# A change to a kernel

A Trainium2 kernel in Tile. Each change is traced through the code before it is run; then its result is given, and at the end why.

## The inputs

From the reference program:

~~~python
kernel_name = 'mk_prb_d2_jaxref_r4_85ad11'
~~~

The reference program's inputs, by name, type and shape:

~~~text
L0_attn_encodings: float32 [8, 1024, 256]
L0_attn_attn_W: float32 [256, 768]
L0_attn_attn_b: float32 [768]
L0_attn_out_W: float32 [256, 256]
L0_attn_out_b: float32 [256]
L0_ffn_router_w: float32 [256, 8]
L0_ffn_router_b: float32 [8]
L0_ffn_expert_w: float32 [8, 256, 256]
L0_ffn_expert_b: float32 [8, 256]
L1_attn_W1: float32 [512, 256]
L1_attn_b1: float32 [512]
L1_attn_W2: float32 [256, 512]
L1_attn_b2: float32 [256]
L1_attn_Wq: float32 [256, 256]
L1_attn_Wk: float32 [256, 256]
L1_attn_Wv: float32 [256, 256]
L1_attn_Wo: float32 [256, 256]
L1_ffn_W_exp: float32 [256, 1024]
L1_ffn_b_exp: float32 [1024]
L1_ffn_up_weights: float32 [10, 512, 2, 2]
L1_ffn_up_bias: float32 [1024]
L1_ffn_down_weights: float32 [10, 512, 2, 2]
L1_ffn_W_con: float32 [1024, 256]
L1_ffn_b_con: float32 [256]
L1_ffn_down_bias: float32 [256]
~~~

## The kernel

This version passes the check below. Parts that the changes do not touch are left out, as marked.

~~~python
import itertools
from collections import deque
from contextlib import ExitStack
import concourse.bass as bass
import concourse.tile as tile
from concourse import mybir
from concourse._compat import with_exitstack
F32 = mybir.dt.float32
F32R = mybir.dt.float32r
BF16 = mybir.dt.bfloat16
I32 = mybir.dt.int32
AF = mybir.ActivationFunctionType
# ... lines 13 to 17 left out
NTOK = 1024
D = 256
P = 128
NT = NTOK // P
NTT = NB * NT
NH = 16
NE = 8
NX = NTT + NE - 1
DH = 1024
NST = 10
LN_EPS = 1e-5
EPS = 1e-6
# ... lines 30 to 36 stand in the diff
EARLY = (1, 2)
GO = 64
PARTS = 3
IDLE = 1
DEFER = (2, 2)
# ... lines 42 to 48 left out
C_ID, C_NEG, C_TRI, C_TRU, C_CLAMP, C_CNT, C_DESC, C_ETA, C_P, C_IOTA, C_END = (
    0, 128, 256, 385, 513, 521, 649, 657, 659, 660, 660 + NX,
)
def chunks(src):
    return src.rearrange("(c p) f -> p c f", p=P)
@with_exitstack
def two_layers(ctx: ExitStack, tc: tile.TileContext, a: dict, out: bass.AP):
    nc = tc.nc
    PE, DVE, ACT, POOL, SP = nc.tensor, nc.vector, nc.scalar, nc.gpsimd, nc.sync
    const = ctx.enter_context(tc.tile_pool(name="const", bufs=1, reuse_waits="tile"))
    small = ctx.enter_context(tc.tile_pool(name="small", bufs=2, reuse_waits="tile"))
    dram = ctx.enter_context(tc.tile_pool(name="dram", bufs=1, space=DRAM))
    def load(pool, name, shape, src):
        t = pool.tile(shape, F32, tag=name, name=name)
        SP.dma_start(t, src)
        return t
    cst = load(const, "cst", [P, C_END], a["consts"])
# ... lines 66 to 72 stand in the diff
    iota = cst[:, C_IOTA : C_IOTA + NX]
    identb = const.tile([P, P], BF16, tag="identb", name="identb")
    DVE.tensor_copy(identb, ident)
    negmask = const.tile([P, 512], F32, tag="negmask", name="negmask")
    POOL.memset(negmask[:, : 512 - P], 0.0)
    POOL.tensor_copy(negmask[:, 512 - P :], cst[:, C_NEG : C_NEG + P])
    ones = const.tile([P, P], F32, tag="ones", name="ones")
    POOL.memset(ones, 1.0)
    half = const.tile([P, NT], F32, tag="half", name="half")
    POOL.memset(half, 0.5)
    nhalf = const.tile([P, NT], F32, tag="nhalf", name="nhalf")
    POOL.memset(nhalf, -0.5)
    masked = const.tile([P, 1], F32, tag="masked", name="masked")
    POOL.memset(masked, MASKED)
# ... lines 87 to 89 left out
    where = const.tile([P, NX], I32, tag="where", name="where")
    stack0 = [const.tile([P, 4, NTOK], BF16, tag=f"{k}0", name=f"{k}0") for k in "qk"]
    psum = ctx.enter_context(tc.tile_pool(name="psum", bufs=1, space=PSUM))
    roles, turns = {}, {}
    def assign(**to):
        for role, banks in to.items():
            roles[role], turns[role] = banks, itertools.cycle(banks)
    def bank(name, role="ms", shape=(P, 512), dt=F32):
        return psum.tile(list(shape), dt, tag=f"bank{next(turns[role])}", name=name)
    def any_bank(name):
        return bank(name, "any")
    def wide():
        assign(mx=(0, 1, 2), sc=(3, 4, 5), av=(6,), ms=(7,), any=(0, 3, 7, 4, 1, 6, 5, 2))
    def spill(name, shape, dt=F32):
        return [dram.tile(shape, dt, tag=f"{name}{b}", name=f"{name}{b}") for b in range(NB)]
# ... lines 105 to 113 stand in the diff
    y2_d = spill("y2", [P, NT, D])
    sorted_d = dram.tile([NX * P, D], F32, tag="sorted", name="sorted")
    mixed_d = dram.tile([NX * P, D], F32, tag="mixed", name="mixed")
    ew_d = dram.tile([NE * P, 4 * D], F32, tag="ew", name="ew")
    we_d = dram.tile([P, 2, 2 * DH], F32, tag="we", name="we")
    wc_d = dram.tile([2, DH, D], F32, tag="wc", name="wc")
    def split(src, hi, lo):
        ACT.copy(hi, src)
        DVE.tensor_tensor(lo, src, hi.bitcast(F32), ALU.subtract)
    def pair(pool, shape, tag, name, bufs=None):
        kw = {} if bufs is None else {"bufs": bufs}
        return tuple(
            pool.tile(shape, F32R, tag=tag + s, name=name + s, **kw) for s in ("_h", "_l")
        )
    def weight(pool, stage, name, shape, src):
        if stage is None:
            with tc.tile_pool(name=f"st_{name}", bufs=2, reuse_waits="tile") as p:
                stage = lambda n, name: p.tile([P, n], F32, tag="stage", name=name)
                return weight(pool, stage, name, shape, src)
        hi, lo = pair(pool, shape, name, name)
        for i, s in enumerate(src):
            n = 1
            for k in shape[2:]:
                n *= k
            t = stage(n, f"{name}_{i}")
            SP.dma_start(t[: shape[0]], s)
            split(t[: shape[0]], hi[:, i], lo[:, i])
        return hi, lo
    def stacked(pool, name, rows, k):
        m, n = sum(r.shape[0] for r in rows), rows[0].shape[-1]
# ... lines 144 to 146 left out
        to = 0
        for r in rows:
# ... lines 149 to 162 left out
    def two_rows(pool, name, rows):
        k = len(rows)
        out = stacked(pool, name, [r.unsqueeze(0) for r in (*rows, *rows)], k)
        one = pool.tile([2 * k, P], F32R, tag=name + "o", name=name + "o")
        DVE.tensor_copy(one, ones[0 : 2 * k])
        return one, out
    def products(ps, terms, first=None):
# ... lines 170 to 177 left out
    def layernorm(x, xn, n):
# ... lines 179 to 187 left out
        for t in range(nt):
            DVE.tensor_scalar(
                xn[:, t, :], x[:, t, :], mv[:, t, 0:1], rs[:, t : t + 1], ALU.subtract, ALU.mult
            )
    def transposing(src, dst, n):
        for c in range(2):
            ps = any_bank(f"tp_{n}_{c}")
            for i in range(4):
                PE.transpose(ps[:, i * P : (i + 1) * P], src[:, i, c * P : (c + 1) * P], ident)
            split(ps, dst[0][:, c], dst[1][:, c])
# ... lines 198 to 214 left out
    def residue(pool, prt, src, bias, n):
        r = pool.tile([P, 512], F32, tag="res", name=f"res_{n}")
        if bias is None:
            DVE.tensor_tensor(r, src, prt[:, 0], ALU.subtract)
        else:
            DVE.scalar_tensor_tensor(r, src, bias, prt[:, 0], ALU.add, ALU.subtract)
        ACT.copy(prt[:, 1], r)
        POOL.tensor_tensor(prt[:, 2], r, prt[:, 1], ALU.subtract)
    def put(dst, prt):
        SP.dma_start(dst.rearrange("s p f -> p s f"), prt)
# ... lines 225 to 231 stand in the diff
            swap = pool.tile([P, P], F32, tag=f"swap{s}", name=f"swap{s}")
            to = swap.rearrange("p (b e r) -> p b e r", e=2, r=1 << s)
            of = ident.rearrange("p (b e r) -> p b e r", e=2, r=1 << s)
            for i in range(2):
                POOL.tensor_copy(to[:, :, i, :], of[:, :, 1 - i, :])
            swaps.append(swap)
        yield
        def scaled(w, by, n):
            t = small.tile([P, D + 1], F32, tag="bft", name=f"bft_{n}")
# ... lines 241 to 273 stand in the diff
                        yield
                w = new
            return w
        def matrix(name, width):
            w = pool.tile([P, 8, D + 1], F32, tag="bfw", name=f"bfw{name}", bufs=3)
            w = w[:, :, :width]
# ... lines 280 to 286 stand in the diff
            PE.matmul(ps[:, : D + 1], m[:, c], w[:, c], start=True, stop=True)
            ACT.copy(new[:, c], ps[:, : D + 1])
            yield
        w = yield from across(new, coef[:, 0], coef[:, 1], range(7, NST), "u")
        DVE.tensor_tensor(bexp, upb, w[:, :, D], ALU.add)
        for dc in range(2):
            for h in range(2):
                ps = any_bank(f"wx_{dc}_{h}")
                for i in range(4):
                    PE.transpose(
                        ps[:, i * P : (i + 1) * P], w[:, 4 * h + i, dc * P : (dc + 1) * P], ident
                    )
                hi, lo = pair(pool, [P, 512], "we", f"we_{dc}_{h}", bufs=2)
                split(ps, hi, lo)
                at = dc * DH + h * 512
                for k, v in enumerate((hi, lo)):
# ... lines 303 to 310 stand in the diff
            hi, lo = pair(pool, [P, 512], "we", f"wc_{c}", bufs=2)
            split(ps, hi[:, :D], lo[:, :D])
            for k, v in enumerate((hi, lo)):
                SP.dma_start(wc_d[k, c * P : (c + 1) * P], v[:, :D].bitcast(F32))
            yield
    def prepare0(done):
        with ExitStack() as es:
            wp = es.enter_context(tc.tile_pool(name="w0", bufs=1, side="right", reuse_waits="tile"))
            work = es.enter_context(tc.tile_pool(name="wk0", bufs=2, side="right", reuse_waits="tile"))
            def load_x(b, h):
                t = work.tile([P, 4, D], F32, tag="x", name=f"x_{b}_{h}")
                SP.dma_start(
# ... lines 323 to 326 left out
            xs = [load_x(*halves[0])]
            rows = lambda n: [a[n][c * P : (c + 1) * P] for c in range(2)]
            stage = lambda n, name: work.tile([P, n], F32, tag="res", name=name)
            wvr = weight(wp, stage, "wvr0", [P, 2, D + NE], rows("wvr0"))
            bvr = two_rows(wp, "bvr0", [a["bvr0"]])
            bqk = load(wp, "bqk0", [P, 4], a["bqk0"])
            wqk = weight(wp, stage, "wqk0", [P, 2, 512], rows("wqk0"))
            xs.append(load_x(*halves[1]))
            zeros = wp.tile([P, 1, D], F32, tag="zeros", name="zeros")
            POOL.memset(zeros, 0.0)
            vals = [wp.tile([P, NH, 2, 16], F32, tag=f"v{i}", name=f"v0_{i}") for i in range(3)]
# ... lines 338 to 340 left out
            gates9 = wp.tile([P, NT, 3, NE + 1], F32, tag="gates9", name="gates9")
# ... lines 342 to 344 left out
            def choose(b, logits):
                n = f"a{b}"
                shape = [P, NT, NE]
# ... lines 348 to 367 left out
                return SP.dma_start(gates_d[b], gates9.rearrange("p t r e -> p t (r e)"))
            def norm(i):
                b, h = halves[i]
                x = xs[i]
                layernorm(x, x, f"a{b}_{h}")
                SP.dma_start(
                    xn_d[b][h * 512 : (h + 1) * 512].rearrange("(t p) d -> p t d", p=P), x
                )
            def flip(i):
                b, h = halves[i]
                xT = pair(work, [P, 2, 512], "xT", f"xT_a{b}_{h}")
                for _ in transposing(xs[i], xT, f"a{b}_{h}"):
# ... lines 380 to 384 left out
            for i, (b, h) in enumerate(halves):
                n = f"a{b}_{h}"
                xT = xT_next
                if h:
                    logits = small.tile([P, NT, NE], F32, tag="lg", name=f"lg_{n}")
                    after = None
                else:
                    carry = small.tile([P, 2, 1], F32, tag="carry", name=f"carry_{n}")
                    POOL.tensor_copy(carry, after)
                    after = carry
                late = work.tile([P, 2, 4, P + 1], F32, tag="later", name=f"later_{n}", bufs=1)
                for k in range(3, -1, -1):
                    t = 4 * h + k
                    ps = any_bank(f"v_{n}_{t}")
                    products(ps[:, : D + NE], by_token(xT, wvr, k), bvr)
                    v = next(turn)
                    put_values(v, ps)
# ... lines 402 to 409 stand in the diff
                        PE.matmul(
                            to[:, c], plain[:, c * P : (c + 1) * P], tri, start=True, stop=True
                        )
                    if after is None:
                        ACT.copy(late[:, :, k], to)
                    else:
                        for c in range(2):
                            ACT.activation(late[:, c, k], to[:, c], AF.Identity, bias=after[:, c])
                    after = late[:, :, k, P : P + 1]
                    yield
                for c in range(2):
                    to = later_d[b][c][:, h * 512 : (h + 1) * 512]
                    SP.dma_start(to.rearrange("p (k q) -> p k q", q=P), late[:, c, :, :P])
                if i + 1 < len(halves):
                    norm(i + 1)
                for c in range(2):
                    cols = slice(h * 512, (h + 1) * 512)
                    for j in range(2):
                        ps = any_bank(f"qk_{n}_{c}_{j}")
                        project(ps, wqk, j * D + c * P, xT, 0)
                        bias = bqk[:, 2 * j + c : 2 * j + c + 1]
                        prt = work.tile([P, 3, 512], BF16, tag="parts", name=f"prt_{n}_{c}_{j}", bufs=3)
                        ACT.activation(prt[:, 0], ps, AF.Identity, bias=bias)
                        residue(work, prt, ps, bias, f"{n}_{c}_{j}")
                        put(parts_d[0][b][j, c][:, :, cols], prt)
                        yield
                    if c == 0 and i + 1 < len(halves):
                        xT_next = flip(i + 1)
                        if i + 2 < len(halves):
                            xs.append(load_x(*halves[i + 2]))
                        yield
                if h == 0:
                    last = choose(b, logits)
                    done.append(b)
                    first = b * NX // NB
# ... lines 445 to 451 left out
            shape = [P, NTT, NE]
            tile8 = lambda name, bufs=None: small.tile(
                shape, F32, tag=name[:3], name=name, **({"bufs": bufs} if bufs else {})
# ... lines 455 to 465 left out
            at, tot = (work.tile(shape, F32, tag="res", name=n) for n in ("at", "tot"))
# ... lines 467 to 472 left out
            while s < NTT:
                new = work.tile(shape, F32, tag="x", name=f"inc_{s}")
# ... lines 475 to 490 left out
            while s < NE:
                new = small.tile([P, NE], F32, tag="end", name=f"end_{s}", bufs=3)
# ... lines 493 to 496 left out
            start = small.tile([P, NE], F32, tag="start", name="start")
            DVE.tensor_tensor(start, end, tiles, ALU.subtract)
            DVE.tensor_scalar(start, start, float(P), None, ALU.mult)
            DVE.tensor_tensor(at, at, inc, ALU.add)
            DVE.tensor_tensor(at, at, start.unsqueeze(1).to_broadcast(shape), ALU.add)
            DVE.tensor_tensor(at, at, hot_all, ALU.mult)
            pos = small.tile([P, NTT], F32, tag="pos", name="pos")
            DVE.tensor_reduce(pos, at, AX.X, ALU.add)
            DVE.tensor_copy(place, pos)
            DVE.tensor_tensor(
                there, iota.unsqueeze(1).to_broadcast(shape_x),
                end.unsqueeze(2).to_broadcast(shape_x), ALU.is_ge,
            )
            row = small.tile([P, NX], F32, tag="row", name="row")
            DVE.tensor_reduce(row, there.rearrange("p e x -> p x e"), AX.X, ALU.add)
            DVE.tensor_scalar(row, row, float(NE - 1), float(P), ALU.min, ALU.mult)
            DVE.tensor_tensor(row, row, part.to_broadcast([P, NX]), ALU.add)
            DVE.tensor_copy(where, row)
            yield
    def attention(layer, finish_with, ready=lambda b: None):
        causal = layer == 0
        n = "ab"[layer]
        per = 38 if causal else 64
        due = lambda i: int((i + 1) * PACE[layer]) > int(i * PACE[layer])
        units = [(b, g) for b in range(NB) for g in range(4)]
        sets = [stack0]
# ... lines 523 to 526 left out
        def load_stack(u):
            b, g = units[u]
            ready(b)
            c, gg = g // 2, g % 2
            for i in range(2):
# ... lines 532 to 541 stand in the diff
            diag = causal and k * 512 + w == (t + 1) * P
            for i, j in enumerate(heads):
                PE.matmul(
                    sc[:, i * w : (i + 1) * w],
                    q[0:96, j, t * P : (t + 1) * P], kk[0:96, j, k * 512 : k * 512 + w],
                    start=True, stop=True,
                )
            for i, j in enumerate(heads):
                top = mms[u][:, t, j, k : k + 1]
                s = sc[:, i * w : (i + 1) * w]
                if diag:
                    junk = small.tile([P, 512], BF16, tag="mxj", name=f"mxj_{n}_{u}_{t}_{k}_{j}")
                    DVE.tensor_tensor_reduce(
                        junk[:, :w], s, negmask[:, 512 - w :], 1.0, -3.0e38, ALU.add, ALU.max, top
# ... lines 556 to 558 left out
        def put_max(u):
            mm = mms.pop(u)
            nm = small.tile([P, 4, NT], F32, tag="nm", name=f"nm_{n}_{u}")
            if causal:
                mx = small.tile([P, NT, 4], F32, tag="mxs", name=f"mxs_{n}_{u}")
                DVE.tensor_reduce(mx, mm, AX.X, ALU.max)
                DVE.tensor_tensor(mx, mx, clamp.unsqueeze(2).to_broadcast([P, NT, 4]), ALU.max)
                POOL.tensor_scalar(nm, mx.rearrange("p t j -> p j t"), -1.0, None, ALU.mult)
            else:
                DVE.tensor_reduce(nm.rearrange("p j t -> p t j"), mm, AX.X, ALU.max, negate=True)
            prt = small.tile([P, 3, 4, NT], BF16, tag="nmp", name=f"nmp_{n}_{u}")
            r = small.tile([P, 4, NT], F32, tag="nmr", name=f"nmr_{n}_{u}")
# ... lines 571 to 574 left out
            yield
            ps = bank(f"nmt_{n}_{u}", "put")
            psb = ps[:96, : P // 2].bitcast(BF16)
            PE.transpose(psb, prt.rearrange("p r j t -> p (r j t)"), identb)
            rows = small.tile([96, P], BF16, tag="nmrow", name=f"nmrow_{n}_{u}")
# ... lines 580 to 600 stand in the diff
                mm = small.tile([P, NT, 4, 2], F32, tag="mm", name=f"mm_{n}_{u}")
                mms[u] = mm
                if causal:
                    POOL.memset(mm[:, 0:4, :, 1], -3.0e38)
                steps = []
                for t in range(NT):
                    top = (t + 1) * P if causal else NTOK
                    for k in range(2):
                        w = min(512, top - k * 512)
                        if w > 0:
                            steps += [(t, k, w, heads) for heads in together(w)]
# ... lines 612 to 623 left out
        steps = itertools.count()
        early = (next(steps) for _ in ahead)
        yield early
        with ExitStack() as es:
            wp = es.enter_context(tc.tile_pool(name=f"wa{n}", bufs=1, reuse_waits="tile"))
            work = es.enter_context(tc.tile_pool(name=f"wka{n}", bufs=2, reuse_waits="tile"))
            for i in range(1, NSET):
                sets.append([
                    wp.tile([P, 4, NTOK], BF16, tag=f"{k}{i}", name=f"{k}{i}{n}") for k in "qk"
                ])
                SP.dma_start(sets[i][1][96:99], stack0[1][96:99])
            finish, load_half, extra = finish_with(wp, work)
            later_work = deque()
            values = {}
            def load_values(u):
                b, g = units[u]
                v = work.tile([P, NT, 4, 32], F32, tag="vals", name=f"vals_{n}{u}", bufs=3)
                SP.dma_start(v, vals_d[layer][b][:, :, 4 * g : 4 * g + 4])
                values[u] = v
            def exp_step(u, h, kt, c0, heads):
                q, kk = sets[u % NSET]
                w, m = 512 - c0, len(heads)
                sc = bank(f"sc_{n}_{u}_{h}_{kt}_{heads[0]}", "sc")
                for i, j in enumerate(heads):
                    PE.matmul(
# ... lines 649 to 651 left out
                p = work.tile([P, 512], F32, tag="p", name=f"p_{n}_{u}_{h}_{kt}_{heads[0]}", bufs=11)
                ACT.activation(p[:, : m * w], sc[:, : m * w], AF.Exp, scale=0.25)
                if causal and kt >= 4 * h:
                    to = p[:, : m * w].rearrange("p (i f) -> p i f", i=m)[:, :, :P]
                    POOL.affine_select(
                        to, to, [[0, m], [1, P]], ALU.is_ge, 0.0, base=0, channel_multiplier=-1,
                    )
                return [p[:, i * w : (i + 1) * w] for i in range(m)]
            def weigh(u, av, kt, last, ps4, c0):
                for i in range(4):
                    PE.matmul(
                        av[32 * i : 32 * i + 32, c0:], values[u][:, kt, i], ps4[i],
                        start=(kt == 0), stop=(kt == last),
                    )
            def put_sums(u, h, av):
                b, g = units[u]
# ... lines 668 to 674 stand in the diff
                oT = pair(work, [P, 2, 512], "oT", f"oT_{m}", bufs=1)
                sums, scales = sums_d[layer][h][b], scale_d[layer][h][b]
                folded = lambda s: s.rearrange("j (w f) -> j w f", f=64)
                def compact(name, src):
                    t = small.tile([P, 64], F32, tag=name, name=f"{name}_{m}")
# ... lines 680 to 712 stand in the diff
                    split(v, oT[0][:, c, :], oT[1][:, c, :])
                    yield
                for _ in range(WAIT[layer]):
                    yield IDLE
                yield from finish(b, h, oT, more)
            for u in range(1, NSET - 1):
# ... lines 719 to 725 left out
            pending = deque()
            now = 0
            for u in range(len(units)):
                b, g = units[u]
                if u + NSET - 1 < len(units):
                    load_stack(u + NSET - 1)
                if u + 1 < len(units):
                    load_values(u + 1)
                for h in range(2):
                    last = 4 * h + 3 if causal else NT - 1
                    cell = {}
                    for kt in range(last + 1):
                        c0 = max(0, kt * P - h * 512) if causal else 0
                        ps4 = []
                        for heads in together(512 - c0):
                            ps4 += exp_step(u, h, kt, c0, heads)
                            next(early, None)
                            now += 1
                            idle = True
                            if later_work:
                                idle = next(later_work[0], later_work)
                                if idle is later_work:
                                    later_work.popleft()
                            if idle and due(now):
                                next(extra, None)
                            while pending and pending[0][0] <= now:
                                pending.popleft()[1]()
                        def block(u=u, h=h, kt=kt, last=last, ps4=ps4, c0=c0, cell=cell):
                            if kt == 0:
                                cell["av"] = bank(f"av_{n}_{u}_{h}", "av")
                            weigh(u, cell["av"], kt, last, ps4, c0)
                            if kt == last:
                                put_sums(u, h, cell["av"])
# ... lines 759 to 766 stand in the diff
    def finish0(wp, work, before):
        ready = []
        def load_half(b, h):
            x = work.tile([P, 4, D], F32, tag="x", name=f"xa_{b}_{h}", bufs=1)
            SP.dma_start(x, a["x"][b, h * 512 : (h + 1) * 512].rearrange("(t p) d -> p t d", p=P))
            g = work.tile([P, 4, 3 * (NE + 1)], F32, tag="gates", name=f"gates_{b}_{h}")
            SP.dma_start(g, gates_d[b][:, 4 * h : 4 * h + 4])
            return x, g
        def finish(b, h, oT, loaded):
            outw, b9 = ready
            x, g = loaded
            gT = work.tile([27, 512], F32R, tag="gT", name=f"gT_{b}_{h}", bufs=1)
            ps = bank(f"gt_{b}_{h}")
            for i in range(4):
                PE.transpose(ps[:27, i * P : (i + 1) * P], g[:, i], ident)
            DVE.tensor_copy(gT, ps[:27, :])
            yield
            for i in range(4):
                ps = bank(f"y_{b}_{h}_{i}")
                products(ps[:, :D], by_token(oT, outw, i), (gT[:, i * P : (i + 1) * P], b9))
                DVE.tensor_tensor(x[:, i, :], ps[:, :D], x[:, i, :], ALU.add)
                yield
            SP.dma_start(x1_d[b][:, 4 * h : 4 * h + 4], x)
        def behind():
            yield from itertools.islice(before, 24)
            rows = [a["outw"][c * P : (c + 1) * P] for c in range(2)]
            ready.append(weight(wp, None, "outw", [P, 2, D], rows))
            yield
            ready.append(stacked(wp, "bias9", [a["bias9"]] * 3, 2 * (NE + 1)))
            yield from before
            with ExitStack() as es:
                pool = es.enter_context(tc.tile_pool(name="wx", bufs=1, side="right", reuse_waits="tile"))
                folding = fold(pool)
                for i, _ in enumerate(itertools.chain(spread(pool), experts(pool))):
                    yield
                    if FOLD[0] <= i < FOLD[1] and (i - FOLD[0]) % FOLD[2] == 0:
                        if next(folding, 1) is None:
                            yield
                yield from folding
            es = ExitStack()
            w1 = es.enter_context(tc.tile_pool(name="w1", bufs=1, side="right", reuse_waits="tile"))
            weights.extend((es, weights1(w1)))
# ... lines 809 to 815 stand in the diff
            )
            hi, lo = pair(pool, [P, 512], "we", f"ew_{e}", bufs=2)
            split(t, hi, lo)
            for k, v in enumerate((hi, lo)):
                SP.dma_start(ew_d[e * P : (e + 1) * P, k * 512 : (k + 1) * 512], v.bitcast(F32))
            yield
    def experts(pool):
        scatters = []
# ... lines 824 to 844 stand in the diff
            ps = bank(f"et_{i}")
            for c in range(2):
                PE.transpose(ps[:, c * P : (c + 1) * P], xs[:, c * P : (c + 1) * P], ident)
            xt = pair(pool, [P, 2, P], "xt", f"xt_{i}", bufs=2)
            split(ps[:, :D], *(v.rearrange("p c t -> p (c t)") for v in xt))
            if i + 2 < NX:
                ready.append(fetch(i + 2))
# ... lines 852 to 860 stand in the diff
        w = src.shape[1]
        POOL.tensor_tensor(t[:, :w], src, half[:, :w], ALU.pow)
        return t[:, :w]
    def squares(y, ss, n):
        DVE.tensor_scalar(y, y, 8.0, -8.0, ALU.min, ALU.max)
        for t in range(y.shape[1]):
            junk = small.tile([P, D - 1], F32, tag="junk", name=f"junk_{n}", bufs=1)
            ACT.activation(junk, y[:, t, 1:], AF.Square, accum_out=ss[:, t : t + 1])
    def lifted(ss, n):
        y0 = small.tile([P, NT], F32, tag="y0", name=f"y0_{n}")
        y0 = y0[:, : ss.shape[1]]
        DVE.tensor_scalar(y0, ss, 1.0, EPS, ALU.add, ALU.add)
        return root("y0r", y0, n)
    def weights1(wp):
        rows = lambda n, k: [a[n][c * P : (c + 1) * P] for c in range(k)]
        b1 = load(wp, "b1", [P, 4], a["b1"])
        w1c = load(wp, "w1c", [P, 4], a["w1c"])
        DVE.tensor_tensor(b1, b1, w1c, ALU.subtract)
        b2 = load(wp, "b2", [P, 2], a["b2"])
        bcs = two_rows(wp, "bcon", [a["bcon"][0], a["bcon"][1]])
        with tc.tile_pool(name="st1", bufs=2, reuse_waits="tile") as p:
            stage = lambda n, name: p.tile([P, n], F32, tag="stage", name=name)
            w1t = weight(wp, stage, "w1t", [P, 2, 512], rows("w1t", 2))
            w2t = weight(wp, stage, "w2t", [P, 4, D], rows("w2t", 4))
            wqk = weight(wp, stage, "wqk1", [P, 2, 512], rows("wqk1", 2))
            wv = weight(wp, stage, "wv1", [P, 2, D], rows("wv1", 2))
        def load_x(b):
            x = wp.tile([P, NT, D], F32, tag="x", name=f"x1_{b}", bufs=2)
            SP.dma_start(x, x1_d[b])
            for t in range(NT):
                y = wp.tile([P, D], F32, tag="y", name=f"y_{b}_{t}", bufs=3)
                at = bass.IndirectOffsetOnAxis(ap=place[:, b * NT + t : b * NT + t + 1], axis=0)
                POOL.indirect_dma_start(y, None, mixed_d, at)
                gate = gate_all[:, b * NT + t : b * NT + t + 1]
                DVE.scalar_tensor_tensor(x[:, t], y, gate, x[:, t], ALU.mult, ALU.add)
# ... lines 896 to 905 left out
    def before1(weights, following):
        b1, b2, bcs, w1t, w2t, wqk, wv, load_x, norm, x_next, xn_next = weights
        with ExitStack() as es:
            wp = es.enter_context(tc.tile_pool(name="w1f", bufs=1, reuse_waits="tile"))
            work = es.enter_context(tc.tile_pool(name="wk1", bufs=2, reuse_waits="tile"))
# ... lines 911 to 913 left out
            we = pair(wp, [P, 2, DH], "we", "we")
            wc = pair(wp, [P, 8, D], "wc", "wc")
# ... lines 916 to 918 left out
            def hidden(name, ps, func, bias):
                f = work.tile([P, 512], F32, tag="f", name=f"f_{name}", bufs=2)
                ins = ACT.activation(f, ps, func, bias=bias)
# ... lines 922 to 928 left out
            def distance(b, xn):
# ... lines 930 to 945 left out
                dn = root("dn", t0, n)
# ... lines 947 to 1007 left out
            def butterfly(b, h, xT, x):
# ... lines 1009 to 1012 left out
                for k in range(8):
# ... lines 1014 to 1016 left out
                    for i in range(4):
                        cols = slice(i * P, (i + 1) * P)
                        to = acc[i // 2][:, i % 2 * D : i % 2 * D + D]
# ... lines 1020 to 1080 left out
    def finish1(wp, work):
# ... lines 1082 to 1086 left out
        def finish(b, h, oT, x):
# ... lines 1088 to 1098 left out
            POOL.tensor_tensor(x, x, o, ALU.add)
            SP.dma_start(
# ... lines 1101 to 1107 left out
    def ready(b):
        while len(done) <= b:
# ... lines 1110 to 1112 left out
    first = attention(0, lambda wp, work: finish0(wp, work, prepare), ready)
    second = attention(1, finish1)
    for _ in first:
# ... lines 1116 to 1120 left out
    for _ in second:
        pass
def _constants(np):
    c = np.zeros((P, C_END), np.float32)
    p = np.arange(P)
    c[:, C_ID : C_ID + P] = np.eye(P)
    c[:, C_NEG : C_NEG + P] = np.where(p[None, :] > p[:, None], -1e30, 0.0)
    c[:, C_TRI : C_TRI + P] = p[:, None] > p[None, :]
    c[:, C_TRI + P] = 1.0
# ... lines 1130 to 1136 stand in the diff
    c[:, C_P] = p
    c[:, C_IOTA:] = np.arange(NX)
    return c
def _layout(np, i):
    f = lambda name: np.asarray(i[name])
    def by_dim(w):
        v = w.reshape(*w.shape[:-1], 2, 8, 16)
        return np.swapaxes(v, -1, -2).reshape(w.shape)
    def columns(v):
        return np.moveaxis(v.reshape(*v.shape[:-1], -1, P), -1, 0)
    def pairs(w):
        own, fwd, bwd = (np.zeros((NST, DH), np.float32) for _ in range(3))
        for s in range(NST):
            v = w[s].reshape(-1, 1 << s, 2, 2)
            to = lambda p, q: np.stack([p, q], axis=1).reshape(DH)
            own[s] = to(v[:, :, 0, 0], v[:, :, 1, 1])
# ... lines 1153 to 1158 stand in the diff
    bq0, bk0, bv0 = (bq[:, 16 * j : 16 * j + 16].reshape(D) for j in range(3))
    up, upf, upb = pairs(f("L1_ffn_up_weights"))
    dn, dnf, dnb = pairs(f("L1_ffn_down_weights"))
    wexpt = np.concatenate([f("L1_ffn_W_exp").T, f("L1_ffn_b_exp")[:, None]], axis=1)
    arrays = {
        "x": f("L0_attn_encodings"),
        "consts": _constants(np),
        "wqk0": np.concatenate([by_dim(q0), by_dim(k0)], axis=1),
        "bqk0": np.concatenate([columns(by_dim(bq0)), columns(by_dim(bk0))], axis=1),
        "wvr0": np.concatenate([v0, f("L0_ffn_router_w")], axis=1),
        "bvr0": np.concatenate([bv0, f("L0_ffn_router_b")]),
        "ew": f("L0_ffn_expert_w"),
        "outw": f("L0_attn_out_W"),
        "bias9": np.concatenate([f("L0_ffn_expert_b"), f("L0_attn_out_b")[None]]),
        "w1t": f("L1_attn_W1").T,
        "b1": columns(f("L1_attn_b1")),
        "w1c": columns(f("L1_attn_W1")[:, 0]),
        "w2t": by_dim(f("L1_attn_W2").T),
        "b2": columns(by_dim(f("L1_attn_b2"))),
        "wqk1": np.concatenate([by_dim(f("L1_attn_Wq").T), by_dim(f("L1_attn_Wk").T)], axis=1),
        "wv1": f("L1_attn_Wv").T,
# ... lines 1180 to 1186 stand in the diff
    return {k: np.ascontiguousarray(v) for k, v in arrays.items()}
def kernel(**inputs):
    import numpy as np
    import concourse.bacc as bacc
    from concourse.bass_utils import run_bass_kernel_spmd
    nc = bacc.Bacc("TRN2", target_bir_lowering=False, num_devices=1)
    arrays, aps = {}, {}
    for name, v in _layout(np, inputs).items():
        arrays[f"in_{name}"] = v
        aps[name] = nc.dram_tensor(
            f"in_{name}", v.shape, mybir.dt.from_np(v.dtype), kind="ExternalInput"
        ).ap()
    out = nc.dram_tensor("out", (NB, NTOK, D), F32, kind="ExternalOutput").ap()
# ... lines 1200 to 1203 left out
~~~

## The check

Each version is built for the chip and then run in the instruction-level simulator with its race detector on. The run must end, and the outputs must be finite and agree with the reference within bounds. A version can fail by a data race, a semaphore race, a deadlock, NaN or inf, wrong values, a read of memory that it has not written, or a refusal by the build. The simulator fills memory that was never written with NaN and refuses most reads of bytes that still belong to an earlier tile. Tile gives a tile its slot at its first write; tiles of one tag take their slots in the order in which the code first writes them, while other ready work may be reordered; a deadlock over slots is found when the kernel is built.

## Change 1, to the kernel above

~~~diff
--- before.py
+++ after.py
@@ -30,7 +30,7 @@
 MASKED = -10000.0
 NSET = 3
 LEAD = (22, 28)
-SLOTS = (((0, 3), (0, 2), (0, 1)), ((0, 1), (0, 1), (0, 1), (1, 2), (1, 2), (2, 3)))
+SLOTS = (((0, 3, 1), (0, 2, 1), (0, 1, 1)), ((0, 1, 3), (1, 2, 2), (2, 3, 1)))
 R0 = dict(mx=(0, 1, 2), sc=(3, 4), av=(5,), ms=(6, 7), any=(6, 7), put=(6, 7), out=(6, 7))
 RF = dict(acc=(0, 1, 2), up=(3, 4), any=(5, 6, 7))
 RL = dict(any=(5, 6), mx=(7,), put=(7,))
@@ -66,7 +66,7 @@
     ident = cst[:, C_ID : C_ID + P]
     tri = cst[:, C_TRI : C_TRI + P + 1]
     clamp = cst[:, C_CLAMP : C_CLAMP + NT]
-    count = cst[:32, C_CNT : C_CNT + P]
+    count = cst[:, C_CNT : C_CNT + P].rearrange("p (h x) -> p h x", h=2)
     desc = cst[:, C_DESC : C_DESC + NE]
     eta = cst[:, C_ETA : C_ETA + 2]
     part = cst[:, C_P : C_P + 1]
@@ -105,9 +105,9 @@
     parts_d = [spill(f"parts{i}_", [2, 2, 3, P, NTOK], BF16) for i in range(2)]
     vals_d = [spill(f"vals{i}_", [P, NT, NH, 32]) for i in range(2)]
     later_d = spill("later", [2, P, NTOK])
-    weight_d = spill("weight", [2, NH, NT, P])
+    weight_d = spill("weight", [NH, NT, P])
     sums_d = [[spill(f"sums{i}{h}_", [NH, 32, 512]) for h in range(2)] for i in range(2)]
-    scale_d = [[spill(f"scale{i}{h}_", [2, NH, 512]) for h in range(2)] for i in range(2)]
+    scale_d = [[spill(f"scale{i}{h}_", [NH, 2, 512]) for h in range(2)] for i in range(2)]
     gates_d = spill("gates", [P, NT, 3 * (NE + 1)])
     xn_d = spill("xn", [NTOK, D])
     x1_d = spill("x1", [P, NT, D])
@@ -225,7 +225,8 @@
     def put_values(vals, ps):
         ACT.copy(vals[:, :, 0, :], ps[:, :D].rearrange("p (j d) -> p j d", d=16))
     def fold(pool):
-        coef = load(pool, "coef", [P, 6, NST, 8], a["coef"])
+        coef = load(pool, "coef", [P, 4, 3, 8], a["coef"])
+        wcoef = load(pool, "wcoef", [P, 2, 2, 7, 2, 8], a["wcoef"])
         upb = load(pool, "upb", [P, 8], a["upb"])
         swaps = []
         for s in range(7):
@@ -241,33 +242,42 @@
             t = t[:, : w.shape[1]]
             ACT.activation(t, w, AF.Copy, scale=by)
             return t
-        def within(own, other, stages, n):
-            m = None
+        def within(which, stages, n):
+            at, pattern = (3, "p c (j b) -> p c j b") if which == 0 else (2, "p c (b j) -> p c b j")
+            m, w = None, 1
             for s in stages:
+                own, other = (wcoef[:, which, i, s].rearrange("p b c -> p c b") for i in range(2))
                 new = pool.tile([P, 8, P], F32, tag="bfm", name=f"bfm{n}{s}", bufs=2)
+                if m is None:
+                    DVE.tensor_tensor(new[:, :, :2], own, other, ALU.add)
+                    m, w = new, 2
+                    yield
+                    continue
+                ps = any_bank(f"bf_{n}_{s}")
+                ps = ps[:, : 8 * w].rearrange("p (c j) -> p c j", c=8)
+                PE.matmul(ps, swaps[s], m[:, :, :w], start=True, stop=True)
                 for c in range(0, 8, 4):
-                    if m is not None:
-                        ps = any_bank(f"bf_{n}_{s}_{c}")
-                        PE.matmul(ps, swaps[s], m[:, c : c + 4], start=True, stop=True)
-                    for i in range(4):
-                        k = c + i
-                        one = ident if m is None else m[:, k]
-                        swapped = swaps[s] if m is None else ps[:, i * P : (i + 1) * P]
-                        t = scaled(one, own[:, s, k : k + 1], f"{n}_{s}_{k}")
-                        DVE.scalar_tensor_tensor(
-                            new[:, k], swapped, other[:, s, k : k + 1], t, ALU.mult, ALU.add
-                        )
-                    yield
-                m = new
+                    chunk = slice(c, c + 4)
+                    tmp = pool.tile([P, 4, P], F32, tag="bft", name=f"bft{n}{s}{c}", bufs=1)
+                    to, own_part = (
+                        t[:, :, : 2 * w].rearrange(pattern, b=2) for t in (new[:, chunk], tmp)
+                    )
+                    entries = lambda t: t.unsqueeze(at).to_broadcast(to.shape)
+                    factors = lambda t: t[:, chunk].unsqueeze(5 - at).to_broadcast(to.shape)
+                    POOL.tensor_tensor(own_part, entries(m[:, chunk, :w]), factors(own), ALU.mult)
+                    DVE.tensor_tensor(to, entries(ps[:, chunk]), factors(other), ALU.mult)
+                    DVE.tensor_tensor(to, to, own_part, ALU.add)
+                m, w = new, 2 * w
+                yield
             return m
         def across(w, own, other, stages, n):
             for s in stages:
                 new = pool.tile([P, 8, D + 1], F32, tag="bfw", name=f"bfw{n}{s}", bufs=3)
                 new = new[:, :, : w.shape[2]]
                 for k in range(8):
-                    t = scaled(w[:, k], own[:, s, k : k + 1], f"{n}_{s}_{k}")
+                    t = scaled(w[:, k], own[:, s - 7, k : k + 1], f"{n}_{s}_{k}")
                     DVE.scalar_tensor_tensor(
-                        new[:, k], w[:, k ^ 1 << s - 7], other[:, s, k : k + 1], t,
+                        new[:, k], w[:, k ^ 1 << s - 7], other[:, s - 7, k : k + 1], t,
                         ALU.mult, ALU.add,
                     )
                     if k % 2:
@@ -280,7 +290,7 @@
             SP.dma_start(w, chunks(a[name]))
             return w
         w = matrix("wexpt", D + 1)
-        m = yield from within(coef[:, 0], coef[:, 2], range(6, -1, -1), "u")
+        m = yield from within(0, range(6, -1, -1), "u")
         new = pool.tile([P, 8, D + 1], F32, tag="bfw", name="bfwu", bufs=3)
         for c in range(8):
             ps = any_bank(f"bfu_{c}")
@@ -303,8 +313,8 @@
                     SP.dma_start(we_d[:, k, at : at + 512], v.bitcast(F32))
                 yield
         w = matrix("wcon", D)
-        w = yield from across(w, coef[:, 3], coef[:, 4], range(NST - 1, 6, -1), "d")
-        m = yield from within(coef[:, 3], coef[:, 5], range(7), "d")
+        w = yield from across(w, coef[:, 2], coef[:, 3], range(NST - 1, 6, -1), "d")
+        m = yield from within(1, range(7), "d")
         for c in range(8):
             ps = any_bank(f"bfd_{c}")[:, :D]
             PE.matmul(ps, m[:, c], w[:, c], start=True, stop=True)
@@ -402,8 +412,8 @@
                     plain = work.tile([P, D], F32, tag="plain", name=f"plain_{n}_{t}")
                     ACT.copy(plain, ps[:, :D])
                     ACT.copy(logits[:, t, :], ps[:, D : D + NE])
+                    yield
                     SP.dma_start(vals_d[0][b][:, t], v.rearrange("p j e d -> p j (e d)"))
-                    yield
                     ps = any_bank(f"later_{n}_{t}")
                     to = ps[:, : 2 * (P + 1)].rearrange("p (c q) -> p c q", c=2)
                     for c in range(2):
@@ -532,10 +542,13 @@
                 src = parts_d[layer][b][i, c].rearrange("s (d j) f -> (s d) j f", j=8)
                 src = src[:, 4 * gg : 4 * gg + 4, :]
                 to = 0
-                for s0, s1 in SLOTS[i]:
+                for s0, s1, times in SLOTS[i]:
                     m = 16 * (s1 - s0)
-                    SP.dma_start(sets[u % NSET][i][to : to + m], src[16 * s0 : 16 * s1])
-                    to += m
+                    each = src[16 * s0 : 16 * s1]
+                    if times > 1:
+                        each = each.unsqueeze(0).to_broadcast([times, m, 4, NTOK])
+                    SP.dma_start(sets[u % NSET][i][to : to + m * times], each)
+                    to += m * times
         def max_step(u, t, k, w, heads):
             q, kk = sets[u % NSET]
             sc = bank(f"mx_{n}_{u}_{t}_{k}_{heads[0]}", "mx")
@@ -580,21 +593,13 @@
             if causal:
                 psf = ps[:32, P : 2 * P]
                 PE.transpose(psf, nm.rearrange("p j t -> p (j t)"), ident)
-                e = small.tile([32, 2, P], F32, tag="e", name=f"e_{n}_{u}")
-                ACT.activation(e[:, 0], psf, AF.Exp, bias=masked[:32], scale=0.25)
-                POOL.tensor_scalar(e[:, 0], e[:, 0], 1.0, None, ALU.min)
-                POOL.tensor_tensor(e[:, 1], e[:, 0], count, ALU.mult)
+                e = small.tile([32, P], F32, tag="e", name=f"e_{n}_{u}")
+                ACT.activation(e, psf, AF.Exp, bias=masked[:32], scale=0.25)
+                POOL.tensor_scalar(e, e, 1.0, None, ALU.min)
                 b, g = units[u]
-                for i in range(2):
-                    SP.dma_start(
-                        weight_d[b][i, 4 * g : 4 * g + 4].rearrange("j t f -> (j t) f"), e[:, i]
-                    )
+                SP.dma_start(weight_d[b][4 * g : 4 * g + 4].rearrange("j t f -> (j t) f"), e)
             DVE.tensor_copy(rows, psb)
-            for i in range(3):
-                SP.dma_start(
-                    sets[u % NSET][0][96 + i : 97 + i].rearrange("o j (t f) -> o (j t) f", f=P),
-                    rows[32 * i : 32 * i + 32],
-                )
+            SP.dma_start(sets[u % NSET][0][96:99].rearrange("r j (t f) -> r (j t) f", f=P), rows)
         def max_stream():
             putting = iter(())
             for u in range(len(units)):
@@ -668,7 +673,7 @@
                 t = work.tile([P, 512], F32, tag="u", name=f"u_{n}_{u}_{h}")
                 ACT.copy(t, av)
                 dst = sums_d[layer][h][b][4 * g : 4 * g + 4]
-                SP.dma_start(dst.rearrange("j r f -> (j r) f"), t)
+                pending.append((now + 1, lambda: SP.dma_start(dst.rearrange("j r f -> (j r) f"), t)))
             def outputs(b, h):
                 more = load_half(b, h)
                 m = f"{n}_{b}_{h}"
@@ -680,33 +685,36 @@
                     SP.dma_start(t, folded(src))
                     return t
                 den = compact("den", sums[:, 16])
-                inv = small.tile([P, 64], F32, tag="inv", name=f"inv_{m}")
+                inv = small.tile([P, 2, 64], F32, tag="inv", name=f"inv_{m}")
                 if causal:
-                    common = weight_d[b][:, :, 4 * h : 4 * h + 4].rearrange("i j t f -> i j (t f)")
-                    e, ec = compact("we", common[0]), compact("wc", common[1])
+                    e = compact("we", weight_d[b][:, 4 * h : 4 * h + 4].rearrange("j t f -> j (t f)"))
+                    ec = small.tile([P, 64], F32, tag="wc", name=f"wc_{m}")
+                    POOL.tensor_tensor(ec, e, count[:, h], ALU.mult)
                     POOL.tensor_tensor(den, den, ec, ALU.add)
-                DVE.reciprocal(inv, den)
-                SP.dma_start(folded(scales[0]), inv)
+                DVE.reciprocal(inv[:, 0], den)
                 if causal:
-                    POOL.tensor_tensor(e, e, inv, ALU.mult)
-                    SP.dma_start(folded(scales[1]), e)
+                    POOL.tensor_tensor(inv[:, 1], e, inv[:, 0], ALU.mult)
+                for i in range(1 + causal):
+                    SP.dma_start(folded(scales[:, i]), inv[:, i])
                 yield
-                def operand(name, c, src):
-                    t = work.tile([P, 512], F32, tag=name, name=f"{name}_{m}_{c}", bufs=1 if causal else 2)
+                k = 1 + causal
+                def operand(name, c, src, shape=(P, 512)):
+                    t = work.tile(
+                        list(shape), F32, tag=name, name=f"{name}_{m}_{c}", bufs=1 if causal else 2
+                    )
                     SP.dma_start(t, src)
                     return t
                 for c in range(2):
                     heads = slice(8 * c, 8 * c + 8)
-                    each = lambda i: scales[i, heads].unsqueeze(1).to_broadcast([8, 16, 512])
                     v = operand("num", c, sums[heads, :16])
-                    r = operand("scale", c, each(0))
+                    each = scales[heads, :k].rearrange("j i f -> j (i f)")
+                    r = operand("scale", c, each.unsqueeze(1).to_broadcast([8, 16, 512 * k]), (P, 512 * k))
                     if causal:
                         late = operand("late", c, later_d[b][c][:, h * 512 : (h + 1) * 512])
-                        share = operand("share", c, each(1))
-                    POOL.tensor_tensor(v, v, r, ALU.mult)
+                    POOL.tensor_tensor(v, v, r[:, :512], ALU.mult)
                     yield from itertools.repeat(IDLE, REST[layer])
                     if causal:
-                        POOL.tensor_tensor(late, late, share, ALU.mult)
+                        POOL.tensor_tensor(late, late, r[:, 512:], ALU.mult)
                         yield from itertools.repeat(IDLE, REST[layer])
                         POOL.tensor_tensor(v, v, late, ALU.add)
                         yield from itertools.repeat(IDLE, REST[layer])
@@ -759,8 +767,8 @@
                                 if units[u][1] == 3:
                                     later_work.append(outputs(units[u][0], h))
                         pending.append((now + LAG, block))
-            for _, f in pending:
-                f()
+            while pending:
+                pending.popleft()[1]()
             for g in (*later_work, extra):
                 for _ in g:
                     pass
@@ -809,7 +817,7 @@
         return finish, load_half, behind()
     def spread(pool):
         for e in range(NE):
-            t = pool.tile([P, 512], F32, tag="ewf", name=f"ewf_{e}", bufs=2)
+            t = pool.tile([P, 512], F32, tag="ewf", name=f"ewf_{e}", bufs=1)
             SP.dma_start(
                 t.rearrange("p (c f) -> p c f", c=2),
                 a["ew"][e].rearrange("(c p) f -> p c f", p=P),
@@ -824,21 +832,26 @@
         for b in range(NB):
             for i in range(NT):
                 t = b * NT + i
-                xs = pool.tile([P, D], F32, tag="xs", name=f"xs_{t}", bufs=3)
-                SP.dma_start(xs, xn_d[b][i * P : (i + 1) * P])
+                if i % 2 == 0:
+                    xs = pool.tile([P, 2, D], F32, tag="xs", name=f"xs_{t}", bufs=2)
+                    SP.dma_start(xs, chunks(xn_d[b][i * P : (i + 2) * P]))
                 at = bass.IndirectOffsetOnAxis(ap=place[:, t : t + 1], axis=0)
-                ins = POOL.indirect_dma_start(sorted_d, at, xs, None).ins
+                ins = POOL.indirect_dma_start(sorted_d, at, xs[:, i % 2], None).ins
                 for other in scatters:
                     tc.declare_no_dep(ins, other, reason="no token has another's place")
                 scatters.append(ins)
                 yield
         def fetch(i):
-            xs = pool.tile([P, D], F32, tag="xs", name=f"xe_{i}", bufs=3)
-            SP.dma_start(xs, sorted_d[i * P : (i + 1) * P])
+            if i % 2 == 0:
+                m = min(2, NX - i)
+                xs = pool.tile([P, 2, D], F32, tag="xe", name=f"xe_{i}", bufs=2)
+                SP.dma_start(xs[:, :m], chunks(sorted_d[i * P : (i + m) * P]))
+                fetched.append(xs)
             w = pool.tile([P, 2, 2, D], F32R, tag="ew", name=f"ew_{i}", bufs=2)
             at = bass.IndirectOffsetOnAxis(ap=where[:, i : i + 1], axis=0)
             POOL.indirect_dma_start(w.rearrange("p k c f -> p (k c f)"), None, ew_d, at)
-            return xs, w
+            return fetched[-1][:, i % 2], w
+        fetched = []
         ready = [fetch(0), fetch(1)]
         for i in range(NX):
             xs, w = ready.pop(0)
@@ -852,9 +865,13 @@
             yield
             ps = bank(f"ey_{i}")
             products(ps[:, :D], by_token(xt, (w[:, 0], w[:, 1]), 0))
-            y = pool.tile([P, D], F32, tag="y", name=f"ey_{i}", bufs=2)
-            ACT.copy(y, ps[:, :D])
-            SP.dma_start(mixed_d[i * P : (i + 1) * P], y)
+            if i % 2 == 0:
+                y = pool.tile([P, 2, D], F32, tag="y", name=f"ey_{i}", bufs=1)
+            ACT.copy(y[:, i % 2], ps[:, :D])
+            if i % 2 or i == NX - 1:
+                SP.dma_start(
+                    chunks(mixed_d[(i - i % 2) * P : (i + 1) * P]), y[:, : i % 2 + 1]
+                )
             yield
     def root(name, src, n):
         t = small.tile([P, NT], F32, tag=name, name=f"{name}_{n}")
@@ -1130,7 +1147,8 @@
     c[:, C_TRU : C_TRU + P] = p[:, None] < p[None, :]
     masked = NTOK - 1 - (np.arange(NT)[None, :] * P + p[:, None])
     c[:, C_CLAMP : C_CLAMP + NT] = np.where(masked > 0, 4.0 * MASKED, -3e38)
-    c[:, C_CNT : C_CNT + P] = NTOK - 1 - (p[:, None] % NT * P + p[None, :])
+    q = np.arange(NTOK).reshape(2, 8, 64)[:, p % 8]
+    c[:, C_CNT : C_CNT + P] = (NTOK - 1 - q).transpose(1, 0, 2).reshape(P, P)
     c[:, C_DESC : C_DESC + NE] = np.arange(NE, 0, -1)
     c[:, C_ETA : C_ETA + 2] = 1.0
     c[0, C_ETA] = -1.0
@@ -1153,6 +1171,13 @@
             fwd[s] = to(v[:, :, 0, 1], v[:, :, 1, 0])
             bwd[s] = to(v[:, :, 1, 0], v[:, :, 0, 1])
         return own, fwd, bwd
+    def by_bit(own, other):
+        out = np.zeros((2, 7, 2, DH), np.float32)
+        for s in range(7):
+            bit = np.arange(DH) >> s & 1
+            out[0, s, bit, np.arange(DH)] = own[s]
+            out[1, s, 1 - bit, np.arange(DH)] = other[s]
+        return out
     w = f("L0_attn_attn_W").reshape(D, NH, 48)
     bq = f("L0_attn_attn_b").reshape(NH, 48)
     q0, k0, v0 = (w[:, :, 16 * j : 16 * j + 16].reshape(D, D) for j in range(3))
@@ -1180,7 +1205,8 @@
         "wo1": f("L1_attn_Wo").T,
         "wexpt": wexpt,
         "upb": columns(f("L1_ffn_up_bias")),
-        "coef": columns(np.stack([up, upf, upb, dn, dnb, dnf])),
+        "coef": columns(np.stack([up, upf, dn, dnb])[:, 7:]),
+        "wcoef": columns(np.stack([by_bit(up, upb), by_bit(dn, dnf)])),
         "wcon": f("L1_ffn_W_con"),
         "bcon": np.tile(np.stack([f("L1_ffn_b_con"), f("L1_ffn_down_bias")]), 2),
     }
~~~

### Trace

1. Hunks in order.
   - SLOTS gains a repeat count.
   - `count` becomes [P,2,64].
   - `weight_d` loses its leading 2; `scale_d` becomes [NH,2,512].
   - `fold` loads `coef` [P,4,3,8] and `wcoef` [P,2,2,7,2,8].
   - `within` grows its matrix by stages; `across` indexes `s - 7`.
   - The `vals_d` store moves behind a `yield`.
   - `load_stack` broadcasts its source.
   - The `e` tile is [32,P]; one DMA writes rows 96:99.
   - `put_sums` defers its store through `pending`.
   - `outputs` merges scale and share.
   - Tail loop pops; `spread` uses bufs=1; `xs`, `xe`, `y` hold pairs; host arrays follow.

2. SLOTS. Old q: (0,3),(0,2),(0,1) gives slots 0,1,2,0,1,0. Old k: 0,0,0,1,1,2. New q: the same ranges with times 1. New k: 0 x3, 1 x2, 2 x1, which is 0,0,0,1,1,2. Rows are 16·6 = 96 both ways. The source `each` is [m,4,NTOK] with m=16; `unsqueeze(0).to_broadcast([3,16,4,1024])` has 48·4·1024 elements, and the destination is [48,4,1024] at partitions `to:to+48`. The destination's partition is dim 0 only. Shapes differ in rank, but element order matches: repeat outer, row inner. A source may repeat. The old `operand` already sent a [8,16,512] broadcast into a [P,512] tile, so a rank mismatch in `dma_start` is an exercised form.

3. `count`. Columns C_CNT to C_DESC are 521 to 649, 128 wide; `rearrange` gives h=2, x=64. Host: `np.arange(1024).reshape(2,8,64)[:, p % 8]` is [2,128,64]; transposed to [128,2,64], reshaped to [128,128]. In `folded`, partition is j·8+w, and w = p%8 holds queries h·512+w·64+f. `1023 - q` matches. The old e[32] row j·8+t held 1023-(t·128+f), the same quantity.

4. `weight_d`. `e` [32,128] goes to [4,NT,P] as "(j t) f": 32 rows. The reader takes `weight_d[b][:, 4h:4h+4]` as [16,512], then `folded` [16,8,64], into [P,64]. The `ec` multiply is on POOL, SBUF only, [P,64] each; legal. `min(1)` before times count is kept.

5. Row DMA. `rows` is [96,P] ordered (r j t). Destination `sets[..][0][96:99]` is [3,4,1024], viewed "r (j t) f" with f=128: r is partitions, j·1024+t·128 = 128·(8j+t) merges. Partition is dim 0 alone. Source dim 0 covers 96 partitions. Volumes 96·128 agree. Is this the "(k p)" trap? No: neither side steps partitions in a later dim.

6. `put_sums`. The lambda captures `dst`, `t` by closure of one call, and `now + 1` is read when called. Is the store traced before `outputs` reads `sums_d`? `put_sums` runs inside `block` popped from `pending`; then `later_work.append(outputs(...))`. The lambda is appended at the tail of `pending`. The loop `while pending and pending[0][0] <= now` pops from the front. Blocks are appended with due `now + LAG`, after the popping loop of the same kt. So at append of the lambda, the FIFO means it waits behind any entries ahead of it, and its own due is `now + 1`.
   Meanwhile `outputs` is in `later_work` at once and is advanced at the next kt: `more = load_half`, then `compact("den", sums[:, 16])` issues the DMA read of `sums_d[layer][h][b]`. Does that read precede the deferred store in trace order?

7. Run it with LAG = L (its value is left out). Block for step n is appended at now=n, due n+L, and is run in step n+L's popping loop. At that moment the entries behind it are n+1..n+L-1 (the entry for step n+L comes after the loop). So with L ≥ 2 the lambda, due n+L+1, sits behind n+1..n+L-1, then block n+L is appended behind it. At step n+L+1 block n+1 is popped; the lambda is reached at step n+2L-1, after block n+L-1. With L=1 the queue is empty behind it and it pops at step n+L+1, still after that step's `next(later_work[0], ...)`, which stands earlier in the body than the `while pending`.
   So for every L the first advance of `outputs` at step n+L+1 precedes the store, if `later_work` holds no earlier generator. Several `yield`s per `exp_step` group also occur: the indentation puts `next(early)` and the rest within the `for heads` loop, so `now` can advance more often; the order within each trip is the same: `later_work` before `pending`. The listed order is therefore fixed by the body and not by LAG.

8. Can an older generator shield it? For b=0, h=0, u=3, no earlier `outputs` exists: `units[u][1] == 3` is first true there, so `later_work[0]` is this generator. It is advanced without the `due` gate. Its first lines have no yield before `den = compact("den", sums[:, 16])`. The `compact` DMA covers `sums[:, 16]`, all 16 heads, in `sums_d[0][0][0]`. Heads 0 to 11 came from u=0,1,2, whose deferred stores were traced long before. Heads 12 to 15 come only from the deferred store of u=3. Before the change the store was issued inside `put_sums`, ahead of the append.
   Does Tile repair this? It builds dependencies from the order of traced accesses, so it sees a read followed by a write and holds the write back. The read takes 4·512 values nobody has written.

9. Does the second reader differ? `operand("num", c, sums[heads, :16])` comes after one yield, so heads 8 to 15 could precede the store too, depending on the left-out LAG; this would only add to the finding.

10. `scale_d`. `folded(scales[:, i])` is [16,512] viewed "j (w f)", 128 runs of 64. `inv[:, i]` is [P,64]. The reader `scales[heads, :k]` as "j (i f)" gives 1024 columns when causal, and `r[:, 512:]` is the share. For layer 1, k=1 and only row 0 is written. Consistent.

11. `within`. First stage: columns 0:2 written by own+other. For s=6 next, w=2: `ps` is 8·2=16 columns; `to` is 4 columns per chunk, "c (j b)" for which=0 with b=2, matching entries broadcast at axis 3 on [P,4,2] and factors at axis 2. The last has w=64, so `ps` is 512 fp32, one bank, and `to` 128 wide. All of `new` is written at the last stage. POOL reads `m` and `wcoef` in SBUF only; DVE takes one PSUM input. Can single-buffer `bft` cycle? Each `tmp` is read by the following DVE add before the next chunk writes it; this closes. `by_bit` gives out[i,s,bit]; [2,2,7,2,1024] through `columns` is [P,2,2,7,2,8], matching the load.

12. `across` with s-7 in 0..2 fits `[:, 7:]`. The pairs: NX = NTT+7; with an even NTT the last i is even, m=1, and `y[:, :1]` is stored. For i=0,1 the fetches append once to `fetched`; fetch(i+2) with odd index uses `fetched[-1]`, its own pair. The `vals_d` store after a yield still precedes the next write of `v` because the rotation is traced later.

13. Weighing. The layout rewrites hold up. The deferred sum store is certain on every schedule: at the first `outputs`, heads 12 to 15 of `sums_d[0][0][0]` are read before their store is traced. Those bytes are unwritten, hence NaN fill; a race is not the form, since the traced order makes the write wait. The forecast is a read of never-written DRAM, with NaN in `den` as the alternative label.

Verdict before the run: it reads memory that it has not written, or goes out of bounds (chance of passing: 8 in 100).

### Result

The version produced NaN or inf.

~~~text
NonfiniteError: sums00_0_135 has 2048 nan elements, 25%
~~~

## Trying a fix

Step 8 found it. The tensor is `sums_d[0][0][0]`, and `compact("den", sums[:, 16])` reads 16·512 = 8192 elements. The 2048 NaN ones, 25%, are heads 12 to 15. A repair can queue `outputs` behind the deferred store, which keeps that store deferred.

~~~diff
--- before.py
+++ after.py
@@ -766,5 +766,6 @@
                                 put_sums(u, h, cell["av"])
                                 if units[u][1] == 3:
-                                    later_work.append(outputs(units[u][0], h))
+                                    start = lambda: later_work.append(outputs(units[u][0], h))
+                                    pending.append((now + 1, start))
                         pending.append((now + LAG, block))
             while pending:
~~~

`put_sums` appends its store to `pending` first, and `start` goes directly behind it, so popping from the front traces the store before `outputs` can read. The final `while pending` loop empties both before `later_work` is drained. `u` and `h` are bound per block. The risk is the later start of `outputs`, which shifts `extra` against it and changes slot and bank order, and a fault elsewhere in the large change that the NaN stopped the run from reaching. Chance of passing: 82 in 100.

The patched version passed the check.

The run confirms that the NaN is gone and that the later start of `outputs` brought no fault the check reports; the patched version was not run on a chip. The patch cures the fault by moving the reader behind the deferred store, which stays deferred. It gives up the earlier start of `outputs`, in both layers. The change's other hunks passed only together, so none is proven alone.

## Why change 1 failed

Tile takes dependencies from the order in which accesses are traced, so a read traced before a write makes the write wait for the read, never the reverse. Before the change, `put_sums` traced its store itself, ahead of `later_work.append(outputs(units[u][0], h))`, and that order alone protected the read. A chip would be harmed (not run): the failing version's traced order would feed leftover DRAM bytes into the denominators.

The trace in hindsight. The forecast was right in its cause. The verdict's form, a read of unwritten memory or out of bounds, was not the form reported, which is NaN, the label that step 13 held as the alternative. Steps 7 and 8 decided it. Step 11 is false in "For s=6 next, w=2": `range(6, -1, -1)` makes s=6 the first stage, so s=5 is the one with w=2. Step 6 is loose in "at the next kt": the advance comes at the next trip of the `for heads` loop, which can lie in the same kt. Step 7 is false in "Several `yield`s per `exp_step` group": that loop body has no `yield`, only several trips per kt; its step numbers, such as n+2L-1, hold only for one trip per `kt`, but the order within a trip, on which the finding rests, stands for any value of the left-out `LAG`. Step 9 is false in "comes after one yield" for heads 8 to 15: the c=1 load also follows the yield after `split` and the `REST` yields, whose count is left out; only heads 12 to 15 lacked their store. The layout rewrites closed in steps 2 to 5 and 10 to 12 stand in it too, which settles those doubts for the simulator.

To carry over. When a write is moved into a deferred queue under Tile, check that every read that needs the written values is still traced after the queue entry runs, since a read traced first is never held for the write.
